# A change to a kernel

A Trainium2 kernel in Tile. Each change is traced through the code before it is run; then its result is given, and at the end why.

## The kernel

This version passes the check below.

~~~python
from contextlib import ExitStack
import concourse.bass as bass
import concourse.tile as tile
from concourse import mybir
from concourse.masks import make_identity
from concourse._compat import with_exitstack
F32 = mybir.dt.float32
F32R = mybir.dt.float32r
BF16 = mybir.dt.bfloat16
U32 = mybir.dt.uint32
AF = mybir.ActivationFunctionType
ALU = mybir.AluOpType
AX = mybir.AxisListType
PSUM = bass.MemoryType.PSUM
P = 128
EPS = 1e-5
CW = 36.0
CS = 44.0
@with_exitstack
def kernel_body(
    ctx: ExitStack,
    tc: tile.TileContext,
    hid: bass.AP,
    hidT: bass.AP,
    vecs: bass.AP,
    wk: bass.AP,
    wv: bass.AP,
    wr: bass.AP,
    wo: bass.AP,
    dw: bass.AP,
    uw: bass.AP,
    out: bass.AP,
):
    nc = tc.nc
    B, T, H = hid.shape
    NC = H // P
    NT = T // P
    EI = uw.shape[0]
    E = dw.shape[1] - EI
    I = EI // E
    NX = 5
    NXB = 6
    groups = [(b, 0, T) for b in range(B)]
    groups[-1:] = [(B - 1, 0, T // 2), (B - 1, T // 2, T)]
    groups[:1] = [(0, 0, T // 2), (0, T // 2, T)]
    nc.scalar.preload_act_table_set("natural_log_exp_and_others")
    const = ctx.enter_context(tc.tile_pool(name="const", bufs=1))
    io = ctx.enter_context(tc.tile_pool(name="io", bufs=1))
    wkp = ctx.enter_context(tc.tile_pool(name="wkv", bufs=2))
    sm = ctx.enter_context(tc.tile_pool(name="small", bufs=2))
    pkv = ctx.enter_context(tc.tile_pool(name="pkv", bufs=2, space=PSUM))
    pz = ctx.enter_context(tc.tile_pool(name="pz", bufs=1, space=PSUM))
    pm = ctx.enter_context(tc.tile_pool(name="pm", bufs=3, space=PSUM))
    vec = const.tile([P, 5, NC], F32)
    nc.sync.dma_start(out=vec, in_=vecs)
    def load_hT(g):
        b, t0, t1 = g
        n = t1 - t0
        ts = []
        for i in range(NC):
            ht = io.tile([P, T + 1], F32, bufs=NC, name="ht")
            nc.sync.dma_start(out=ht[:, 0:n + 1], in_=hidT[b, i * P:(i + 1) * P, t0:t1 + 1])
            ts.append(ht)
        return ts
    class Mix:
        def __init__(self, g):
            self.n = g[2] - g[1]
            self.ht = load_hT(g)
            self.d, self.rec = {}, {}
            self.hl = ({}, {})
        def mix(self, out, i, col):
            n = self.n
            nc.vector.scalar_tensor_tensor(
                out, self.d[i][:, 0:n], vec[:, col, i:i + 1], self.ht[i][:, 0:n], ALU.mult, ALU.add)
        def diff(self, i):
            n = self.n
            d = io.tile([P, T], F32, bufs=NC, name="d")
            nc.vector.tensor_tensor(d[:, 0:n], self.ht[i][:, 1:n + 1], self.ht[i][:, 0:n], ALU.subtract)
            self.d[i] = d
        def rec_part(self, i):
            r = io.tile([P, T], F32, bufs=NC, name="rec")
            self.rec[i] = r[:, 0:self.n]
            self.mix(self.rec[i], i, 4)
        def kv_part(self, q, i):
            n = self.n
            f = wkp.tile([P, T], F32, bufs=2, name="mixf")
            f = f[:, 0:n]
            self.mix(f, i, 2 + q)
            hi = io.tile([P, T], F32R, bufs=NC, name=f"hi{q}")
            nc.scalar.copy(hi[:, 0:n], f)
            lo = io.tile([P, T], F32R, bufs=NC, name=f"lo{q}")
            nc.vector.tensor_tensor(lo[:, 0:n], f, hi[:, 0:n], ALU.subtract)
            self.hl[q][i] = (hi[:, 0:n], lo[:, 0:n])
    mix = Mix(groups[0])
    ident = const.tile([P, P], F32)
    make_identity(nc, ident)
    cw_b = const.tile([P, 1], F32)
    nc.gpsimd.memset(cw_b, CW)
    cs_b = const.tile([P, 1], F32)
    nc.gpsimd.memset(cs_b, CS)
    mhalf = const.tile([P, 1], F32)
    nc.gpsimd.memset(mhalf, -0.5)
    iota = const.tile([P, E], F32)
    for e in range(E):
        nc.gpsimd.memset(iota[:, e:e + 1], float(e))
    whl = {}
    def load_w(w):
        sts = []
        for i in range(NC):
            st = io.tile([P, H], F32, bufs=NXB, name="xt")
            nc.sync.dma_start(out=st, in_=w[i * P:(i + 1) * P, :])
            sts.append(st)
        return sts
    def split_w(nm, st, eng):
        hi = const.tile([P, NC, H], F32R, name=nm + "hi")
        lo = const.tile([P, NC, H], F32R, name=nm + "lo")
        for i in range(NC):
            nc.scalar.copy(hi[:, i, :], st[i])
            eng.tensor_tensor(lo[:, i, :], st[i], hi[:, i, :], ALU.subtract)
        whl[nm] = (hi, lo)
    wr_t = const.tile([P, NC, H], F32)
    for i in range(NC):
        nc.sync.dma_start(out=wr_t[:, i, :], in_=wr[i * P:(i + 1) * P, :])
    st_k = load_w(wk)
    st_v = load_w(wv)
    dE = const.tile([P, NC], F32)
    nc.scalar.activation(dE, vec[:, 0, :], AF.Exp)
    ndE = const.tile([P, NC], F32)
    nc.gpsimd.tensor_scalar(ndE, dE, -1.0, None, ALU.mult)
    cwf = const.tile([P, NC], F32)
    nc.gpsimd.tensor_scalar(cwf, vec[:, 1, :], -1.0, CW, ALU.mult, ALU.add)
    def split_mm(ps, wname, hl, c):
        whi, wlo = whl[wname]
        last = 3 * NC - 1
        j = 0
        cs = slice(c * P, (c + 1) * P)
        for i in range(NC):
            h, l = hl[i]
            for w, x in ((whi, h), (whi, l), (wlo, h)):
                nc.tensor.matmul(ps, lhsT=w[:, i, cs], rhs=x, start=j == 0, stop=j == last)
                j += 1
    carry = {}
    class Unit:
        def __init__(self, g, mix, c):
            self.mix, self.c = mix, c
            self.t0 = g[1]
            self.n = g[2] - g[1]
            self.more = g[2] < T
            self.ns = self.n + 1 if self.more else self.n
            self.cr = carry.get(c)
            if self.more:
                carry[c] = sm.tile([P, 3], F32, bufs=NC + 1, name="carry")
        def key(self):
            n, ns, c = self.n, self.ns, self.c
            kp = pkv.tile([P, T], F32, name="kp")[:, 0:n]
            split_mm(kp, "k", self.mix.hl[0], c)
            mt = wkp.tile([P, T], F32, bufs=1, name="mt")
            if self.t0 == 0:
                nc.gpsimd.memset(mt[:, 0:1], -1e38)
                m0 = -1e38
            else:
                m0 = self.cr[:, 0:1]
                nc.gpsimd.tensor_copy(mt[:, 0:1], m0)
            nc.vector.tensor_tensor_scan(
                mt[:, 1:ns], ndE[:, c:c + 1].to_broadcast([P, ns - 1]), kp[:, 0:ns - 1],
                m0, ALU.add, ALU.max)
            x = wkp.tile([P, 3, T], F32, bufs=NX, name="x")
            self.x = x[:, :, 0:n]
            self.u = self.x[:, 2, :]
            nc.vector.tensor_tensor(self.u, kp, mt[:, 0:n], ALU.subtract)
            if self.more:
                nc.gpsimd.tensor_copy(carry[c][:, 0:1], mt[:, n:n + 1])
        def weights(self):
            c, u, x = self.c, self.u, self.x
            nc.scalar.activation(x[:, 0, :], u, AF.Relu, bias=dE[:, c:c + 1])
            nc.scalar.activation(x[:, 1, :], u, AF.Relu, bias=ndE[:, c:c + 1], scale=-1.0)
            nc.scalar.activation(x[:, 0:2, :], x[:, 0:2, :], AF.Exp, scale=-1.0)
            nc.scalar.activation(x[:, 2, :], u, AF.Relu, bias=cwf[:, c:c + 1], scale=-1.0)
            nc.scalar.activation(x[:, 2, :], x[:, 2, :], AF.Exp, scale=-1.0, bias=cw_b)
        def rec(self):
            n, c = self.n, self.c
            cs = slice(c * P, (c + 1) * P)
            zp = pz.tile([P, T], F32, name="zp")[:, 0:n]
            for i in range(NC):
                nc.tensor.matmul(zp, lhsT=wr_t[:, i, cs], rhs=self.mix.rec[i],
                                 start=i == 0, stop=i == NC - 1)
            z = wkp.tile([P, T], F32, bufs=NC, name="z")[:, 0:n]
            nc.scalar.activation(z, zp, AF.Relu, bias=cs_b)
            nc.scalar.activation(z, z, AF.Exp, scale=-1.0, bias=cs_b)
            nc.scalar.activation(z, z, AF.Ln, bias=1.0)
            self.z = z
        def val(self, yh, yl):
            n, ns, c, z = self.n, self.ns, self.c, self.z
            vp = pkv.tile([P, T], F32, name="vp")[:, 0:n]
            split_mm(vp, "v", self.mix.hl[1], c)
            x = self.x
            sd = wkp.tile([P, 2, T], F32, name="sd")
            if self.t0 == 0:
                nc.gpsimd.memset(sd[:, :, 0:1], 0.0)
                s0 = (0.0, 0.0)
            else:
                s0 = (self.cr[:, 1:2], self.cr[:, 2:3])
                nc.gpsimd.tensor_copy(sd[:, :, 0], self.cr[:, 1:3])
            den, num = sd[:, 0, 0:n], sd[:, 1, 0:n]
            nc.vector.tensor_tensor_scan(
                sd[:, 0, 1:ns], x[:, 0, 0:ns - 1], x[:, 1, 0:ns - 1], s0[0], ALU.mult, ALU.add)
            nc.vector.tensor_tensor(den, den, x[:, 2, :], ALU.add)
            nc.scalar.activation(den, den, AF.Ln)
            nc.vector.tensor_tensor(
                x[:, 1:3, :], x[:, 1:3, :], vp.unsqueeze(1).to_broadcast([P, 2, n]), ALU.mult)
            nc.vector.tensor_tensor_scan(
                sd[:, 1, 1:ns], x[:, 0, 0:ns - 1], x[:, 1, 0:ns - 1], s0[1], ALU.mult, ALU.add)
            if self.more:
                nc.gpsimd.tensor_copy(carry[c][:, 1:3], sd[:, :, n])
            nc.vector.tensor_tensor(z, z, den, ALU.add)
            nc.scalar.activation(z, z, AF.Exp, scale=-1.0)
            nc.vector.tensor_tensor(num, num, x[:, 2, :], ALU.add)
            nc.vector.tensor_tensor(num, num, z, ALU.mult)
            nc.scalar.copy(yh[:, c, 0:n], num)
            nc.vector.tensor_tensor(yl[:, c, 0:n], num, yh[:, c, 0:n], ALU.subtract)
    def add_norm(xt, ps):
        st = sm.tile([P, 5], F32, bufs=6, name="ln")
        tot, nm, sq, r, nb = (st[:, i:i + 1] for i in range(5))
        nc.vector.scalar_tensor_tensor(xt, ps, 1.0, xt, ALU.mult, ALU.add, accum_out=tot)
        nc.gpsimd.tensor_scalar(nm, tot, -1.0 / H, None, ALU.mult)
        junk = wkp.tile([P, H], BF16, bufs=1, name="junk")
        nc.scalar.activation(junk, xt, AF.Square, bias=nm, accum_out=sq)
        nc.gpsimd.tensor_scalar(sq, sq, 1.0 / H, EPS, ALU.mult, ALU.add)
        nc.gpsimd.tensor_tensor(r, sq, mhalf, ALU.pow)
        nc.gpsimd.tensor_tensor(nb, nm, r, ALU.mult)
        nc.scalar.activation(xt, xt, AF.Identity, scale=r, bias=nb)
    class Post:
        def __init__(self, g, yh, yl, tiles):
            self.b, self.t0 = g[0], g[1]
            self.yh, self.yl, self.tiles = yh, yl, tiles
            self.k = len(tiles)
            self.x = []
            for j in tiles:
                xt = io.tile([P, H], F32, bufs=NXB, name="xt")
                t = self.t0 + j * P
                nc.sync.dma_start(out=xt, in_=hid[self.b, t:t + P, :])
                self.x.append(xt)
        def proj(self):
            whi, wlo = whl["o"]
            for xt, j in zip(self.x, self.tiles):
                ps = pm.tile([P, H], F32, name="pm")
                ts = slice(j * P, (j + 1) * P)
                n = 0
                for i in range(NC):
                    for w, y in ((whi, self.yh), (whi, self.yl), (wlo, self.yh)):
                        nc.tensor.matmul(ps, lhsT=y[:, i, ts], rhs=w[:, i, :],
                                         start=n == 0, stop=n == 3 * NC - 1)
                        n += 1
                add_norm(xt, ps)
        def down(self):
            k = self.k
            hp = pm.tile([P, 2, EI + E], F32, name="pm")[:, 0:k, :]
            for q, xt in enumerate(self.x):
                tp = pm.tile([P, NC, P], F32, name="pm")
                for i in range(NC):
                    nc.tensor.transpose(tp[:, i, :], xt[:, i * P:(i + 1) * P], ident)
                xT = wkp.tile([P, NC, P], F32, bufs=2, name="xT")
                nc.scalar.copy(xT, tp)
                for i in range(NC):
                    nc.tensor.matmul(hp[:, q, :], lhsT=xT[:, i, :], rhs=dw_t[:, i, :],
                                     start=i == 0, stop=i == NC - 1)
            lg = sm.tile([P, 2, E], F32, name="lg")[:, 0:k, :]
            mx = sm.tile([P, 2], F32, name="mx")[:, 0:k]
            nc.vector.tensor_reduce(mx, hp[:, :, EI:EI + E], AX.X, ALU.max)
            nc.vector.tensor_tensor(lg, hp[:, :, EI:EI + E],
                                    mx.unsqueeze(2).to_broadcast([P, k, E]), ALU.subtract)
            nc.scalar.activation(lg, lg, AF.Exp)
            s = wkp.tile([P, 2, EI], F32, bufs=2, name="sg")[:, 0:k, :]
            hh = hp[:, :, 0:EI]
            nc.scalar.activation(s, hh, AF.Relu, bias=cs_b)
            nc.scalar.activation(s, s, AF.Exp, scale=-1.0, bias=cs_b)
            nc.scalar.activation(s, s, AF.Ln, bias=1.0)
            nc.scalar.activation(s, s, AF.Exp, scale=-1.0)
            nc.vector.tensor_reduce(mx, lg, AX.X, ALU.add)
            nc.vector.reciprocal(mx, mx)
            nc.gpsimd.tensor_tensor(lg, lg, mx.unsqueeze(2).to_broadcast([P, k, E]), ALU.mult)
            m8 = sm.tile([P, 2, 8], F32, name="m8")
            i8 = sm.tile([P, 2, 8], U32, name="i8")
            for q in range(k):
                nc.vector.max(m8[:, q, :], lg[:, q, :])
                nc.vector.max_index(i8[:, q, :], m8[:, q, :], lg[:, q, :])
            fi = sm.tile([P, 2, 2], F32, name="fi")[:, 0:k, :]
            nc.gpsimd.tensor_copy(fi, i8[:, 0:k, 0:2])
            g = sm.tile([P, 2, 2, E], F32, name="g")[:, :, 0:k, :]
            nc.vector.tensor_tensor(
                g, iota.unsqueeze(1).unsqueeze(1).to_broadcast([P, 2, k, E]),
                fi.rearrange("p t q -> p q t").unsqueeze(3).to_broadcast([P, 2, k, E]),
                ALU.is_equal)
            gs = sm.tile([P, 2, E], F32, name="gs")[:, 0:k, :]
            nc.gpsimd.tensor_tensor(gs, g[:, 0], g[:, 1], ALU.add)
            nc.gpsimd.tensor_tensor(lg, lg, gs, ALU.mult)
            nc.vector.tensor_tensor(s, s, hh, ALU.mult)
            sv = s.rearrange("p t (e i) -> p (t e) i", e=E)
            nc.vector.tensor_tensor(
                sv, sv,
                lg.rearrange("p t e -> p (t e)").unsqueeze(2).to_broadcast([P, k * E, I]),
                ALU.mult)
            ap_ = pm.tile([P, 2, P], F32, name="pm")
            for q in range(k):
                nc.tensor.transpose(ap_[:, q, :], s[:, q, :], ident)
            self.aT = wkp.tile([P, 2, P], F32, bufs=2, name="aT")
            nc.scalar.copy(self.aT[:, 0:k, :], ap_[:, 0:k, :])
        def up(self):
            for q, (xt, j) in enumerate(zip(self.x, self.tiles)):
                ps = pm.tile([P, H], F32, name="pm")
                nc.tensor.matmul(ps, lhsT=self.aT[:, q, :], rhs=uw_t, start=True, stop=True)
                add_norm(xt, ps)
                t = self.t0 + j * P
                nc.sync.dma_start(out=out[self.b, t:t + P, :], in_=xt)
    def plan(posts):
        steps = [[], [], [], []]
        for i, p in enumerate(posts):
            for j, f in enumerate(("proj", "down", "up")):
                steps[i + j].append((p, f))
        return steps
    for i in range(NC):
        mix.diff(i)
        mix.rec_part(i)
    split_w("k", st_k, nc.vector)
    for i in range(NC):
        mix.kv_part(0, i)
    split_w("v", st_v, nc.gpsimd)
    split_w("o", load_w(wo), nc.gpsimd)
    dw_t = const.tile([P, NC, EI + E], F32)
    nc.sync.dma_start(out=dw_t, in_=dw.rearrange("(i p) o -> p i o", p=P))
    uw_t = const.tile([P, H], F32)
    nc.sync.dma_start(out=uw_t, in_=uw)
    prev = []
    for gi, g in enumerate(groups):
        nt = (g[2] - g[1]) // P
        nxt = groups[gi + 1] if gi + 1 < len(groups) else None
        units = [Unit(g, mix, c) for c in range(NC)]
        for c in range(NC):
            if gi == 0:
                units[c].rec()
                units[c].key()
            else:
                units[c].key()
                units[c].rec()
            units[c].weights()
            mix.kv_part(1, c)
        yh = io.tile([P, NC, T], F32R, bufs=1, name="yh")
        yl = io.tile([P, NC, T], F32R, bufs=1, name="yl")
        if nxt:
            mixn = Mix(nxt)
        posts = [Post(*p) for p in prev]
        steps = [[getattr(p, f) for p, f in st] for st in plan(posts)]
        for c in range(NC):
            for f in steps[c]:
                f()
            units[c].val(yh, yl)
            if nxt:
                mixn.diff(c)
                mixn.kv_part(0, c)
                mixn.rec_part(c)
        if nxt:
            mix = mixn
        prev = [(g, yh, yl, list(range(j, min(j + 2, nt)))) for j in range(0, nt, 2)]
    posts = [Post(g, yh, yl, [j]) for j in range(nt)]
    for f in ("proj", "down", "up"):
        for p in posts:
            getattr(p, f)()
_OUTS = [((8, 512, 512), 'float32')]
def kernel(**inputs):
    import numpy as _np
    import concourse.bacc as _bacc
    import concourse.tile as _tile
    from concourse import mybir as _mybir
    from concourse.bass_utils import run_bass_kernel_spmd as _run
    x = {k.replace("L0_attn_", "").replace("L0_ffn_", ""): _np.asarray(v) for k, v in inputs.items()}
    B, T, H = x["hidden"].shape
    E, I = x["down_w"].shape[:2]
    hT = _np.zeros((B, H, T + 1), x["hidden"].dtype)
    hT[:, :, 1:] = x["hidden"].transpose(0, 2, 1)
    vecs = _np.stack([x[n].reshape(H // 128, 128) for n in (
        "time_decay", "time_first", "time_mix_key", "time_mix_value", "time_mix_receptance")])
    feed = {
        "hid": x["hidden"],
        "hidT": hT,
        "vecs": vecs.transpose(2, 0, 1),
        "wk": x["Wk"], "wv": x["Wv"], "wr": x["Wr"], "wo": x["Wo"],
        "dw": _np.concatenate([x["down_w"].reshape(E * I, H).T, x["router_w"].T], axis=1),
        "uw": x["up_w"].transpose(0, 2, 1).reshape(E * I, H),
    }
    nc = _bacc.Bacc("TRN2", target_bir_lowering=False, num_devices=1)
    arrays, args = {}, []
    for name, a in feed.items():
        a = _np.ascontiguousarray(a)
        arrays[f"in_{name}_dram"] = a
        args.append(nc.dram_tensor(f"in_{name}_dram", a.shape, _mybir.dt.from_np(a.dtype), kind="ExternalInput").ap())
    for i, (shape, dtype) in enumerate(_OUTS):
        dt = _mybir.dt.from_np(_np.dtype(dtype))
        args.append(nc.dram_tensor(f"out_{i}_dram", shape, dt, kind="ExternalOutput").ap())
    with _tile.TileContext(nc) as tc:
        kernel_body(tc, *args)
    r = _run(nc, [arrays], core_ids=[0])
    return r.results[0]["out_0_dram"]
~~~

## The check

Each version is built for the chip and then run in the instruction-level simulator with its race detector on. The run must end, and the outputs must be finite and agree with the reference within bounds. A version can fail by a data race, a semaphore race, a deadlock, NaN or inf, wrong values, a read of memory that it has not written, or a refusal by the build. The simulator fills memory that was never written with NaN and refuses most reads of bytes that still belong to an earlier tile. Tile gives a tile its slot at its first write; tiles of one tag take their slots in the order in which the code first writes them, while other ready work may be reordered; a deadlock over slots is found when the kernel is built.

## Change 1, to the kernel above

~~~diff
--- before.py
+++ after.py
@@ -16,6 +16,33 @@
 EPS = 1e-5
 CW = 36.0
 CS = 44.0
+ECW = 4.31123154711519523e15
+ECS = 1.28516001143593082e19
+PLAN = {
+    "load": (-1.00, 0.02),
+    "diff": (-0.60, 0.20),
+    "keymix": (-0.58, 0.20),
+    "recmix": (-0.56, 0.10),
+    "valmix": (0.05, 0.20),
+    "key": (0.00, 0.10),
+    "weights": (0.02, 0.10),
+    "rec": (0.05, 0.10),
+    "val": (0.42, 0.14),
+    "den": (0.40, 0.14),
+    "ev": (0.44, 0.14),
+    "y": (0.46, 0.14),
+    "res": (0.80, 0.02),
+    "proj": (1.40, 0.05),
+    "down": (1.55, 0.10),
+    "gate": (1.56, 0.10),
+    "mid": (1.58, 0.10),
+    "up": (1.65, 0.05),
+}
+NATIVE = 4
+NX = 5
+NXB = 6
+SPLIT_FIRST = (256, 256)
+SPLIT_LAST = (256, 256)
 @with_exitstack
 def kernel_body(
     ctx: ExitStack,
@@ -34,15 +61,9 @@
     nc = tc.nc
     B, T, H = hid.shape
     NC = H // P
-    NT = T // P
     EI = uw.shape[0]
     E = dw.shape[1] - EI
     I = EI // E
-    NX = 5
-    NXB = 6
-    groups = [(b, 0, T) for b in range(B)]
-    groups[-1:] = [(B - 1, 0, T // 2), (B - 1, T // 2, T)]
-    groups[:1] = [(0, 0, T // 2), (0, T // 2, T)]
     nc.scalar.preload_act_table_set("natural_log_exp_and_others")
     const = ctx.enter_context(tc.tile_pool(name="const", bufs=1))
     io = ctx.enter_context(tc.tile_pool(name="io", bufs=1))
@@ -53,49 +74,8 @@
     pm = ctx.enter_context(tc.tile_pool(name="pm", bufs=3, space=PSUM))
     vec = const.tile([P, 5, NC], F32)
     nc.sync.dma_start(out=vec, in_=vecs)
-    def load_hT(g):
-        b, t0, t1 = g
-        n = t1 - t0
-        ts = []
-        for i in range(NC):
-            ht = io.tile([P, T + 1], F32, bufs=NC, name="ht")
-            nc.sync.dma_start(out=ht[:, 0:n + 1], in_=hidT[b, i * P:(i + 1) * P, t0:t1 + 1])
-            ts.append(ht)
-        return ts
-    class Mix:
-        def __init__(self, g):
-            self.n = g[2] - g[1]
-            self.ht = load_hT(g)
-            self.d, self.rec = {}, {}
-            self.hl = ({}, {})
-        def mix(self, out, i, col):
-            n = self.n
-            nc.vector.scalar_tensor_tensor(
-                out, self.d[i][:, 0:n], vec[:, col, i:i + 1], self.ht[i][:, 0:n], ALU.mult, ALU.add)
-        def diff(self, i):
-            n = self.n
-            d = io.tile([P, T], F32, bufs=NC, name="d")
-            nc.vector.tensor_tensor(d[:, 0:n], self.ht[i][:, 1:n + 1], self.ht[i][:, 0:n], ALU.subtract)
-            self.d[i] = d
-        def rec_part(self, i):
-            r = io.tile([P, T], F32, bufs=NC, name="rec")
-            self.rec[i] = r[:, 0:self.n]
-            self.mix(self.rec[i], i, 4)
-        def kv_part(self, q, i):
-            n = self.n
-            f = wkp.tile([P, T], F32, bufs=2, name="mixf")
-            f = f[:, 0:n]
-            self.mix(f, i, 2 + q)
-            hi = io.tile([P, T], F32R, bufs=NC, name=f"hi{q}")
-            nc.scalar.copy(hi[:, 0:n], f)
-            lo = io.tile([P, T], F32R, bufs=NC, name=f"lo{q}")
-            nc.vector.tensor_tensor(lo[:, 0:n], f, hi[:, 0:n], ALU.subtract)
-            self.hl[q][i] = (hi[:, 0:n], lo[:, 0:n])
-    mix = Mix(groups[0])
     ident = const.tile([P, P], F32)
     make_identity(nc, ident)
-    cw_b = const.tile([P, 1], F32)
-    nc.gpsimd.memset(cw_b, CW)
     cs_b = const.tile([P, 1], F32)
     nc.gpsimd.memset(cs_b, CS)
     mhalf = const.tile([P, 1], F32)
@@ -103,121 +83,176 @@
     iota = const.tile([P, E], F32)
     for e in range(E):
         nc.gpsimd.memset(iota[:, e:e + 1], float(e))
-    whl = {}
-    def load_w(w):
-        sts = []
-        for i in range(NC):
-            st = io.tile([P, H], F32, bufs=NXB, name="xt")
-            nc.sync.dma_start(out=st, in_=w[i * P:(i + 1) * P, :])
-            sts.append(st)
-        return sts
-    def split_w(nm, st, eng):
-        hi = const.tile([P, NC, H], F32R, name=nm + "hi")
-        lo = const.tile([P, NC, H], F32R, name=nm + "lo")
-        for i in range(NC):
-            nc.scalar.copy(hi[:, i, :], st[i])
-            eng.tensor_tensor(lo[:, i, :], st[i], hi[:, i, :], ALU.subtract)
-        whl[nm] = (hi, lo)
-    wr_t = const.tile([P, NC, H], F32)
-    for i in range(NC):
-        nc.sync.dma_start(out=wr_t[:, i, :], in_=wr[i * P:(i + 1) * P, :])
-    st_k = load_w(wk)
-    st_v = load_w(wv)
     dE = const.tile([P, NC], F32)
     nc.scalar.activation(dE, vec[:, 0, :], AF.Exp)
     ndE = const.tile([P, NC], F32)
     nc.gpsimd.tensor_scalar(ndE, dE, -1.0, None, ALU.mult)
     cwf = const.tile([P, NC], F32)
     nc.gpsimd.tensor_scalar(cwf, vec[:, 1, :], -1.0, CW, ALU.mult, ALU.add)
-    def split_mm(ps, wname, hl, c):
+    whl = {}
+    def load_w(w, chunks=range(NC)):
+        sts = []
+        for i in chunks:
+            st = io.tile([P, H], F32, bufs=NXB, name="xt")
+            nc.sync.dma_start(out=st, in_=w[i * P:(i + 1) * P, :])
+            sts.append(st)
+        return sts
+    def split_w(nm, sts, eng):
+        hi = const.tile([P, len(sts), H], F32R, name=nm + "hi")
+        lo = const.tile([P, len(sts), H], F32R, name=nm + "lo")
+        for i, st in enumerate(sts):
+            nc.scalar.copy(hi[:, i, :], st)
+            eng.tensor_tensor(lo[:, i, :], st, hi[:, i, :], ALU.subtract)
+        whl[nm] = (hi, lo)
+    def split_mm(ps, wname, hl, c, start=True, stop=True):
         whi, wlo = whl[wname]
-        last = 3 * NC - 1
+        last = 3 * len(hl) - 1
         j = 0
         cs = slice(c * P, (c + 1) * P)
-        for i in range(NC):
-            h, l = hl[i]
+        for i, (h, l) in enumerate(hl):
             for w, x in ((whi, h), (whi, l), (wlo, h)):
-                nc.tensor.matmul(ps, lhsT=w[:, i, cs], rhs=x, start=j == 0, stop=j == last)
+                nc.tensor.matmul(ps, lhsT=w[:, i, cs], rhs=x,
+                                 start=start and j == 0, stop=stop and j == last)
                 j += 1
     carry = {}
-    class Unit:
-        def __init__(self, g, mix, c):
-            self.mix, self.c = mix, c
-            self.t0 = g[1]
-            self.n = g[2] - g[1]
-            self.more = g[2] < T
+    class Group:
+        def __init__(self, b, t0, t1):
+            self.b, self.t0, self.t1 = b, t0, t1
+            self.n = t1 - t0
+            self.more = t1 < T
             self.ns = self.n + 1 if self.more else self.n
+            self.ht, self.d, self.rc, self.rs = {}, {}, {}, {}
+            self.hl = ({}, {})
+            self.x, self.z, self.vp, self.sd = {}, {}, {}, {}
+        def load(self, p):
+            n = self.n
+            ht = io.tile([P, 2, T + 1], F32, bufs=2, name="ht")
+            nc.sync.dma_start(
+                out=ht[:, :, 0:n + 1],
+                in_=hidT[self.b, 2 * p * P:2 * (p + 1) * P, self.t0:self.t1 + 1].rearrange(
+                    "(i p) t -> p i t", p=P))
+            self.ht[p] = ht
+        def diff(self, p):
+            n = self.n
+            d = io.tile([P, 2, T], F32, bufs=2, name="d")
+            self.d[p] = d[:, :, 0:n]
+            nc.vector.tensor_tensor(self.d[p], self.ht[p][:, :, 1:n + 1], self.ht[p][:, :, 0:n],
+                                    ALU.subtract)
+        def mix(self, out, i, col):
+            nc.vector.scalar_tensor_tensor(
+                out, self.d[i // 2][:, i % 2, :], vec[:, col, i:i + 1],
+                self.ht[i // 2][:, i % 2, 0:self.n], ALU.mult, ALU.add)
+        def split(self, chunks, col, name, bufs):
+            n, w = self.n, len(chunks)
+            f = wkp.tile([P, 2, T], F32, bufs=1, name="mixf")
+            f = f[:, 0:w, 0:n]
+            for q, i in enumerate(chunks):
+                self.mix(f[:, q, :], i, col)
+            hi = io.tile([P, w, T], F32R, bufs=bufs, name=name + "h")
+            hi = hi[:, :, 0:n]
+            nc.scalar.copy(hi, f)
+            lo = io.tile([P, w, T], F32R, bufs=bufs, name=name + "l")
+            lo = lo[:, :, 0:n]
+            nc.vector.tensor_tensor(lo, f, hi, ALU.subtract)
+            return [(hi[:, q, :], lo[:, q, :]) for q in range(w)]
+        def keymix(self, p):
+            self.hl[0][p] = self.split((2 * p, 2 * p + 1), 2, "key", 2)
+        def valmix(self, p):
+            self.hl[1][p] = self.split((2 * p, 2 * p + 1), 3, "val", 2)
+        def recmix(self, i):
+            if i < NATIVE:
+                r = io.tile([P, T], F32, bufs=NATIVE, name="rec")
+                self.rc[i] = r[:, 0:self.n]
+                self.mix(self.rc[i], i, 4)
+            else:
+                self.rs[i], = self.split((i,), 4, "rec", NC - NATIVE)
+        def key(self, c):
+            n, ns = self.n, self.ns
+            kp = pkv.tile([P, T], F32, name="kp")[:, 0:n]
+            split_mm(kp, "k", self.hl[0][0] + self.hl[0][1], c)
+            mt = wkp.tile([P, T], F32, bufs=1, name="mt")
             self.cr = carry.get(c)
-            if self.more:
-                carry[c] = sm.tile([P, 3], F32, bufs=NC + 1, name="carry")
-        def key(self):
-            n, ns, c = self.n, self.ns, self.c
-            kp = pkv.tile([P, T], F32, name="kp")[:, 0:n]
-            split_mm(kp, "k", self.mix.hl[0], c)
-            mt = wkp.tile([P, T], F32, bufs=1, name="mt")
             if self.t0 == 0:
                 nc.gpsimd.memset(mt[:, 0:1], -1e38)
                 m0 = -1e38
             else:
-                m0 = self.cr[:, 0:1]
+                m0 = carry[c][:, 0:1]
                 nc.gpsimd.tensor_copy(mt[:, 0:1], m0)
             nc.vector.tensor_tensor_scan(
                 mt[:, 1:ns], ndE[:, c:c + 1].to_broadcast([P, ns - 1]), kp[:, 0:ns - 1],
                 m0, ALU.add, ALU.max)
             x = wkp.tile([P, 3, T], F32, bufs=NX, name="x")
-            self.x = x[:, :, 0:n]
-            self.u = self.x[:, 2, :]
-            nc.vector.tensor_tensor(self.u, kp, mt[:, 0:n], ALU.subtract)
+            self.x[c] = x[:, :, 0:n]
+            nc.vector.tensor_tensor(self.x[c][:, 2, :], kp, mt[:, 0:n], ALU.subtract)
             if self.more:
-                nc.gpsimd.tensor_copy(carry[c][:, 0:1], mt[:, n:n + 1])
-        def weights(self):
-            c, u, x = self.c, self.u, self.x
+                cr = sm.tile([P, 1], F32, bufs=NC + 1, name="carrym")
+                nc.gpsimd.tensor_copy(cr, mt[:, n:n + 1])
+                carry[c] = cr
+        def weights(self, c):
+            x = self.x[c]
+            u = x[:, 2, :]
             nc.scalar.activation(x[:, 0, :], u, AF.Relu, bias=dE[:, c:c + 1])
             nc.scalar.activation(x[:, 1, :], u, AF.Relu, bias=ndE[:, c:c + 1], scale=-1.0)
-            nc.scalar.activation(x[:, 0:2, :], x[:, 0:2, :], AF.Exp, scale=-1.0)
-            nc.scalar.activation(x[:, 2, :], u, AF.Relu, bias=cwf[:, c:c + 1], scale=-1.0)
-            nc.scalar.activation(x[:, 2, :], x[:, 2, :], AF.Exp, scale=-1.0, bias=cw_b)
-        def rec(self):
-            n, c = self.n, self.c
+            nc.scalar.activation(u, u, AF.Relu, bias=cwf[:, c:c + 1], scale=-1.0)
+            nc.scalar.activation(x, x, AF.Exp, scale=-1.0)
+        def rec(self, c):
+            n = self.n
             cs = slice(c * P, (c + 1) * P)
             zp = pz.tile([P, T], F32, name="zp")[:, 0:n]
-            for i in range(NC):
-                nc.tensor.matmul(zp, lhsT=wr_t[:, i, cs], rhs=self.mix.rec[i],
+            for i in range(NATIVE):
+                nc.tensor.matmul(zp, lhsT=wr_t[:, i, cs], rhs=self.rc[i],
                                  start=i == 0, stop=i == NC - 1)
+            if NATIVE < NC:
+                split_mm(zp, "r", [self.rs[i] for i in range(NATIVE, NC)], c, start=NATIVE == 0)
             z = wkp.tile([P, T], F32, bufs=NC, name="z")[:, 0:n]
             nc.scalar.activation(z, zp, AF.Relu, bias=cs_b)
-            nc.scalar.activation(z, z, AF.Exp, scale=-1.0, bias=cs_b)
-            nc.scalar.activation(z, z, AF.Ln, bias=1.0)
-            self.z = z
-        def val(self, yh, yl):
-            n, ns, c, z = self.n, self.ns, self.c, self.z
-            vp = pkv.tile([P, T], F32, name="vp")[:, 0:n]
-            split_mm(vp, "v", self.mix.hl[1], c)
-            x = self.x
+            nc.scalar.activation(z, z, AF.Exp, scale=-1.0)
+            nc.scalar.activation(z, z, AF.Ln, scale=ECS, bias=1.0)
+            self.z[c] = z
+        def val(self, c):
+            self.vp[c] = pkv.tile([P, T], F32, name="vp")[:, 0:self.n]
+            split_mm(self.vp[c], "v", self.hl[1][0] + self.hl[1][1], c)
+        def den(self, c):
+            n, ns, x = self.n, self.ns, self.x[c]
             sd = wkp.tile([P, 2, T], F32, name="sd")
+            self.sd[c] = sd
             if self.t0 == 0:
                 nc.gpsimd.memset(sd[:, :, 0:1], 0.0)
-                s0 = (0.0, 0.0)
+                s0 = 0.0
             else:
-                s0 = (self.cr[:, 1:2], self.cr[:, 2:3])
-                nc.gpsimd.tensor_copy(sd[:, :, 0], self.cr[:, 1:3])
-            den, num = sd[:, 0, 0:n], sd[:, 1, 0:n]
+                s0 = carry[c, "s"][:, 0:1]
+                nc.gpsimd.tensor_copy(sd[:, :, 0], carry[c, "s"])
             nc.vector.tensor_tensor_scan(
-                sd[:, 0, 1:ns], x[:, 0, 0:ns - 1], x[:, 1, 0:ns - 1], s0[0], ALU.mult, ALU.add)
-            nc.vector.tensor_tensor(den, den, x[:, 2, :], ALU.add)
+                sd[:, 0, 1:ns], x[:, 0, 0:ns - 1], x[:, 1, 0:ns - 1], s0, ALU.mult, ALU.add)
+            if self.more:
+                self.cs = sm.tile([P, 2], F32, bufs=NC + 1, name="carrys")
+                nc.gpsimd.tensor_copy(self.cs[:, 0:1], sd[:, 0, n:n + 1])
+            den = sd[:, 0, 0:n]
+            nc.vector.scalar_tensor_tensor(den, x[:, 2, :], ECW, den, ALU.mult, ALU.add)
             nc.scalar.activation(den, den, AF.Ln)
+        def ev(self, c):
+            n, ns, x, sd = self.n, self.ns, self.x[c], self.sd[c]
             nc.vector.tensor_tensor(
-                x[:, 1:3, :], x[:, 1:3, :], vp.unsqueeze(1).to_broadcast([P, 2, n]), ALU.mult)
+                x[:, 1:3, :], x[:, 1:3, :],
+                self.vp[c].unsqueeze(1).to_broadcast([P, 2, n]), ALU.mult)
+            s0 = 0.0 if self.t0 == 0 else carry[c, "s"][:, 1:2]
             nc.vector.tensor_tensor_scan(
-                sd[:, 1, 1:ns], x[:, 0, 0:ns - 1], x[:, 1, 0:ns - 1], s0[1], ALU.mult, ALU.add)
+                sd[:, 1, 1:ns], x[:, 0, 0:ns - 1], x[:, 1, 0:ns - 1], s0, ALU.mult, ALU.add)
             if self.more:
-                nc.gpsimd.tensor_copy(carry[c][:, 1:3], sd[:, :, n])
+                nc.gpsimd.tensor_copy(self.cs[:, 1:2], sd[:, 1, n:n + 1])
+                carry[c, "s"] = self.cs
+        def y(self, c):
+            n, x, z = self.n, self.x[c], self.z[c]
+            if c == 0:
+                self.yh = io.tile([P, NC, T], F32R, bufs=1, name="yh")
+                self.yl = io.tile([P, NC, T], F32R, bufs=1, name="yl")
+            den, num = self.sd[c][:, 0, 0:n], self.sd[c][:, 1, 0:n]
             nc.vector.tensor_tensor(z, z, den, ALU.add)
             nc.scalar.activation(z, z, AF.Exp, scale=-1.0)
-            nc.vector.tensor_tensor(num, num, x[:, 2, :], ALU.add)
+            nc.vector.scalar_tensor_tensor(num, x[:, 2, :], ECW, num, ALU.mult, ALU.add)
             nc.vector.tensor_tensor(num, num, z, ALU.mult)
-            nc.scalar.copy(yh[:, c, 0:n], num)
-            nc.vector.tensor_tensor(yl[:, c, 0:n], num, yh[:, c, 0:n], ALU.subtract)
+            nc.scalar.copy(self.yh[:, c, 0:n], num)
+            nc.vector.tensor_tensor(self.yl[:, c, 0:n], num, self.yh[:, c, 0:n], ALU.subtract)
     def add_norm(xt, ps):
         st = sm.tile([P, 5], F32, bufs=6, name="ln")
         tot, nm, sq, r, nb = (st[:, i:i + 1] for i in range(5))
@@ -230,52 +265,47 @@
         nc.gpsimd.tensor_tensor(nb, nm, r, ALU.mult)
         nc.scalar.activation(xt, xt, AF.Identity, scale=r, bias=nb)
     class Post:
-        def __init__(self, g, yh, yl, tiles):
-            self.b, self.t0 = g[0], g[1]
-            self.yh, self.yl, self.tiles = yh, yl, tiles
+        def __init__(self, g, tiles):
+            self.g, self.tiles = g, tiles
             self.k = len(tiles)
-            self.x = []
-            for j in tiles:
-                xt = io.tile([P, H], F32, bufs=NXB, name="xt")
-                t = self.t0 + j * P
-                nc.sync.dma_start(out=xt, in_=hid[self.b, t:t + P, :])
-                self.x.append(xt)
-        def proj(self):
+            self.x = {}
+        def res(self, q):
+            xt = io.tile([P, H], F32, bufs=NXB, name="xt")
+            t = self.g.t0 + self.tiles[q] * P
+            nc.sync.dma_start(out=xt, in_=hid[self.g.b, t:t + P, :])
+            self.x[q] = xt
+        def proj(self, q):
             whi, wlo = whl["o"]
-            for xt, j in zip(self.x, self.tiles):
-                ps = pm.tile([P, H], F32, name="pm")
-                ts = slice(j * P, (j + 1) * P)
-                n = 0
-                for i in range(NC):
-                    for w, y in ((whi, self.yh), (whi, self.yl), (wlo, self.yh)):
-                        nc.tensor.matmul(ps, lhsT=y[:, i, ts], rhs=w[:, i, :],
-                                         start=n == 0, stop=n == 3 * NC - 1)
-                        n += 1
-                add_norm(xt, ps)
+            j = self.tiles[q]
+            ps = pm.tile([P, H], F32, name="pm")
+            ts = slice(j * P, (j + 1) * P)
+            n = 0
+            for i in range(NC):
+                for w, y in ((whi, self.g.yh), (whi, self.g.yl), (wlo, self.g.yh)):
+                    nc.tensor.matmul(ps, lhsT=y[:, i, ts], rhs=w[:, i, :],
+                                     start=n == 0, stop=n == 3 * NC - 1)
+                    n += 1
+            add_norm(self.x[q], ps)
         def down(self):
-            k = self.k
-            hp = pm.tile([P, 2, EI + E], F32, name="pm")[:, 0:k, :]
-            for q, xt in enumerate(self.x):
+            self.hp = pm.tile([P, 2, EI + E], F32, name="pm")[:, 0:self.k, :]
+            for q in range(self.k):
+                xt = self.x[q]
                 tp = pm.tile([P, NC, P], F32, name="pm")
                 for i in range(NC):
                     nc.tensor.transpose(tp[:, i, :], xt[:, i * P:(i + 1) * P], ident)
                 xT = wkp.tile([P, NC, P], F32, bufs=2, name="xT")
                 nc.scalar.copy(xT, tp)
                 for i in range(NC):
-                    nc.tensor.matmul(hp[:, q, :], lhsT=xT[:, i, :], rhs=dw_t[:, i, :],
+                    nc.tensor.matmul(self.hp[:, q, :], lhsT=xT[:, i, :], rhs=dw_t[:, i, :],
                                      start=i == 0, stop=i == NC - 1)
+        def gate(self):
+            k, hp = self.k, self.hp
             lg = sm.tile([P, 2, E], F32, name="lg")[:, 0:k, :]
             mx = sm.tile([P, 2], F32, name="mx")[:, 0:k]
             nc.vector.tensor_reduce(mx, hp[:, :, EI:EI + E], AX.X, ALU.max)
             nc.vector.tensor_tensor(lg, hp[:, :, EI:EI + E],
                                     mx.unsqueeze(2).to_broadcast([P, k, E]), ALU.subtract)
             nc.scalar.activation(lg, lg, AF.Exp)
-            s = wkp.tile([P, 2, EI], F32, bufs=2, name="sg")[:, 0:k, :]
-            hh = hp[:, :, 0:EI]
-            nc.scalar.activation(s, hh, AF.Relu, bias=cs_b)
-            nc.scalar.activation(s, s, AF.Exp, scale=-1.0, bias=cs_b)
-            nc.scalar.activation(s, s, AF.Ln, bias=1.0)
-            nc.scalar.activation(s, s, AF.Exp, scale=-1.0)
             nc.vector.tensor_reduce(mx, lg, AX.X, ALU.add)
             nc.vector.reciprocal(mx, mx)
             nc.gpsimd.tensor_tensor(lg, lg, mx.unsqueeze(2).to_broadcast([P, k, E]), ALU.mult)
@@ -294,77 +324,91 @@
             gs = sm.tile([P, 2, E], F32, name="gs")[:, 0:k, :]
             nc.gpsimd.tensor_tensor(gs, g[:, 0], g[:, 1], ALU.add)
             nc.gpsimd.tensor_tensor(lg, lg, gs, ALU.mult)
+            self.lg = lg
+        def mid(self):
+            k = self.k
+            s = wkp.tile([P, 2, EI], F32, bufs=2, name="sg")[:, 0:k, :]
+            hh = self.hp[:, :, 0:EI]
+            nc.scalar.activation(s, hh, AF.Relu, bias=cs_b)
+            nc.scalar.activation(s, s, AF.Exp, scale=-1.0)
+            nc.scalar.activation(s, s, AF.Ln, scale=ECS, bias=1.0)
+            nc.scalar.activation(s, s, AF.Exp, scale=-1.0)
             nc.vector.tensor_tensor(s, s, hh, ALU.mult)
             sv = s.rearrange("p t (e i) -> p (t e) i", e=E)
             nc.vector.tensor_tensor(
                 sv, sv,
-                lg.rearrange("p t e -> p (t e)").unsqueeze(2).to_broadcast([P, k * E, I]),
+                self.lg.rearrange("p t e -> p (t e)").unsqueeze(2).to_broadcast([P, k * E, I]),
                 ALU.mult)
             ap_ = pm.tile([P, 2, P], F32, name="pm")
             for q in range(k):
                 nc.tensor.transpose(ap_[:, q, :], s[:, q, :], ident)
             self.aT = wkp.tile([P, 2, P], F32, bufs=2, name="aT")
             nc.scalar.copy(self.aT[:, 0:k, :], ap_[:, 0:k, :])
-        def up(self):
-            for q, (xt, j) in enumerate(zip(self.x, self.tiles)):
-                ps = pm.tile([P, H], F32, name="pm")
-                nc.tensor.matmul(ps, lhsT=self.aT[:, q, :], rhs=uw_t, start=True, stop=True)
-                add_norm(xt, ps)
-                t = self.t0 + j * P
-                nc.sync.dma_start(out=out[self.b, t:t + P, :], in_=xt)
-    def plan(posts):
-        steps = [[], [], [], []]
-        for i, p in enumerate(posts):
-            for j, f in enumerate(("proj", "down", "up")):
-                steps[i + j].append((p, f))
-        return steps
-    for i in range(NC):
-        mix.diff(i)
-        mix.rec_part(i)
+        def up(self, q):
+            xt = self.x[q]
+            ps = pm.tile([P, H], F32, name="pm")
+            nc.tensor.matmul(ps, lhsT=self.aT[:, q, :], rhs=uw_t, start=True, stop=True)
+            add_norm(xt, ps)
+            t = self.g.t0 + self.tiles[q] * P
+            nc.sync.dma_start(out=out[self.g.b, t:t + P, :], in_=xt)
+    cuts = [(b, 0, T) for b in range(B)]
+    def cut(b, sizes):
+        at = [sum(sizes[:i]) for i in range(len(sizes) + 1)]
+        return [(b, s, e) for s, e in zip(at, at[1:])]
+    cuts[-1:] = cut(B - 1, SPLIT_LAST)
+    cuts[:1] = cut(0, SPLIT_FIRST)
+    steps = []
+    start = 0.0
+    for gi, (b, t0, t1) in enumerate(cuts):
+        g = Group(b, t0, t1)
+        unit = g.n / T
+        nt = g.n // P
+        def at(name, k, fn, *a):
+            first, step = PLAN[name]
+            steps.append((start + unit * (first + step * k), len(steps), fn, a))
+        for p in range(NC // 2):
+            for nm in ("load", "diff", "keymix", "valmix"):
+                at(nm, p, getattr(g, nm), p)
+        for c in range(NC):
+            for nm in ("recmix", "key", "weights", "rec", "val", "den", "ev", "y"):
+                at(nm, c, getattr(g, nm), c)
+        w = 2 if gi + 1 < len(cuts) else 1
+        for j in range(0, nt, w):
+            p = Post(g, list(range(j, j + w)))
+            for q in range(w):
+                at("res", j + q, p.res, q)
+                at("proj", j + q, p.proj, q)
+                at("up", j + q, p.up, q)
+            for nm in ("down", "gate", "mid"):
+                at(nm, j / 2, getattr(p, nm))
+        start += unit
+    steps.sort(key=lambda s: s[:2])
+    first = [s for s in steps if s[0] < 0]
+    rest = steps[len(first):]
+    for s in first:
+        if s[2].__name__ == "load":
+            s[2](*s[3])
+    wr_t = const.tile([P, NATIVE, H], F32, name="wr_t")
+    for i in range(NATIVE):
+        nc.sync.dma_start(out=wr_t[:, i, :], in_=wr[i * P:(i + 1) * P, :])
+    st_k = load_w(wk)
+    for s in first:
+        if s[2].__name__ in ("diff", "recmix"):
+            s[2](*s[3])
     split_w("k", st_k, nc.vector)
-    for i in range(NC):
-        mix.kv_part(0, i)
-    split_w("v", st_v, nc.gpsimd)
+    for s in first:
+        if s[2].__name__ not in ("load", "diff", "recmix"):
+            s[2](*s[3])
+    split_w("v", load_w(wv), nc.gpsimd)
+    if NATIVE < NC:
+        split_w("r", load_w(wr, range(NATIVE, NC)), nc.gpsimd)
     split_w("o", load_w(wo), nc.gpsimd)
     dw_t = const.tile([P, NC, EI + E], F32)
     nc.sync.dma_start(out=dw_t, in_=dw.rearrange("(i p) o -> p i o", p=P))
     uw_t = const.tile([P, H], F32)
     nc.sync.dma_start(out=uw_t, in_=uw)
-    prev = []
-    for gi, g in enumerate(groups):
-        nt = (g[2] - g[1]) // P
-        nxt = groups[gi + 1] if gi + 1 < len(groups) else None
-        units = [Unit(g, mix, c) for c in range(NC)]
-        for c in range(NC):
-            if gi == 0:
-                units[c].rec()
-                units[c].key()
-            else:
-                units[c].key()
-                units[c].rec()
-            units[c].weights()
-            mix.kv_part(1, c)
-        yh = io.tile([P, NC, T], F32R, bufs=1, name="yh")
-        yl = io.tile([P, NC, T], F32R, bufs=1, name="yl")
-        if nxt:
-            mixn = Mix(nxt)
-        posts = [Post(*p) for p in prev]
-        steps = [[getattr(p, f) for p, f in st] for st in plan(posts)]
-        for c in range(NC):
-            for f in steps[c]:
-                f()
-            units[c].val(yh, yl)
-            if nxt:
-                mixn.diff(c)
-                mixn.kv_part(0, c)
-                mixn.rec_part(c)
-        if nxt:
-            mix = mixn
-        prev = [(g, yh, yl, list(range(j, min(j + 2, nt)))) for j in range(0, nt, 2)]
-    posts = [Post(g, yh, yl, [j]) for j in range(nt)]
-    for f in ("proj", "down", "up"):
-        for p in posts:
-            getattr(p, f)()
+    for s in rest:
+        s[2](*s[3])
 _OUTS = [((8, 512, 512), 'float32')]
 def kernel(**inputs):
     import numpy as _np
~~~

### Trace

1. Hunks in order.
   - Constants: `ECW`, `ECS`, `PLAN`, `NATIVE = 4`, and splits of 256+256.
   - `cw_b`, the old `Mix` and the old `Unit` go.
   - `load_w`/`split_w`/`split_mm` take lists.
   - `Group` brings paired tiles: `ht` [P,2,513] bufs 2, `d` [P,2,512] bufs 2, `mixf` [P,2,512] bufs 1, key/val h and l bufs 2, and split carries `carrym`/`carrys`.
   - The Exp biases move into `scale=ECS` and a multiply by `ECW`.
   - `Post` is cut into res/proj/down/gate/mid/up.
   - The nested issue loop becomes a list sorted by `start + unit * (first + step * k)`.

2. Space, with B=8, T=H=512, NC=4, EI=128, E=8 (the `max` of 8 and the [P,2,P] transpose fit this). Sizes are per partition in bytes, rounded to 32.
   - const: 800 small + 8192 `wr_t` + 49152 for the six hi/lo tiles + 2176 + 2048 = 62368.
   - io: `ht` 8256, `d` 8192, key/val 32768, `rec` 8192, `xt` 12288, `yh`/`yl` 16384 = 86080.
   - wkp: 4096+2048+30720+8192+8192+1024+4096+2048+2048 = 62464.
   - small: about 1408.
   - The total is 212320 against about 208 KiB. The old version differs by +64 for `ht`, +32 for `cw_b` and −160 for the second carry tag, so it held 212256. The 64-byte growth leaves about 500.
   - PSUM: pkv 2 tags × 2, pz 1, pm 3 = 8 banks, unchanged.

3. Arithmetic. `exp(CW - r)` becomes `ECW * exp(-r)`, and e^36 = 4.311e15 matches. `Ln(ECS*z + 1)` with e^44 = 1.285e19 matches the old bias form. With r = relu(CW − first − u), a large r makes exp(−r) tiny. Nothing here is certain to fail. The immediates are ordinary fp32.

4. Producers before readers, group 0 (start 0, unit 0.5).
   - diff: −0.30, −0.20. recmix: −0.28, −0.23, −0.18, −0.13. keymix: −0.29, −0.19. All are in `first`, and `diff` precedes the `recmix` that uses it.
   - valmix: 0.025, 0.125. den 0.20, val 0.21, ev 0.22, y 0.23 for c=0; `self.vp[c]` is set before `ev`.
   - `self.cs` is made in den(c) at 0.20+0.07c and consumed in ev(c) at 0.22+0.07c, before den(c+1). The shared attribute is not overwritten early.
   - `carry[c, "s"]` for c=3 is set at 0.43, and group 1's den begins at 0.5+0.20 = 0.70.
   - Naming is sound here.

5. Do the half-length groups and the full-length ones interleave in bufs=2 tags? Starts are g0 0.0, g1 0.5, g2 1.0 (unit 1), g3 2.0. Loads:
   - g0: −0.50, −0.49.
   - g1: 0.5+0.5·(−1.00) = 0.0, and 0.5+0.5·(−0.98) = 0.01.
   - g2: 1.0−1.00 = 0.0, and 0.02.
   
   The tie at 0.0 is broken by `len(steps)`, so g1 p0 comes before g2 p0. The first-write order of tag `ht` is therefore g0.0, g0.1, g1.0, g2.0, g1.1, g2.1. Group 2's first pair goes ahead of group 1's second.

6. Slots of `ht`, two of them. g0.0 and g0.1 fill both. Their last reader is `valmix` (0.025 and 0.125), because `mix` reads `self.ht[i // 2]`. Then g1.0 and g2.0 take the slots. g1.1 needs g1.0 or g2.0 released. g1.0's last reader is g1 valmix p0 at 0.5+0.5·0.05 = 0.525. g2.0's is g2 valmix p0 at 1.05.

7. Can g1 valmix p0 run before g1.1 is loaded? Its data (`ht` g1.0, `d` g1.0) is there. But it writes `f = wkp.tile([P, 2, T], F32, bufs=1, name="mixf")`. The `mixf` order around it is g1 keymix p0 (0.21), g1 keymix p1 (0.5+0.5·(−0.38) = 0.31), g2 keymix p0 (0.42), g1 valmix p0 (0.525). Tiles of one tag are first written in code order, so g1 valmix p0 must follow g1 keymix p1. That keymix reads `self.ht[1]`, which is g1.1. The chain is: g1.1 load → slot of g1.0 → g1 valmix p0 → `mixf` → g1 keymix p1 → g1.1 load. It closes on itself. The other slot does not open it: g2.0 is held until g2 valmix p0, whose `mixf` is later still.

8. Does reordering of ready work help? No instruction of the cycle is ever ready, and the tag order is fixed.

9. Second place, tag `d`, bufs 2. First writes are g0 (−0.30, −0.20), g1 (0.20, 0.30), g2 p0 (1.0−0.60 = 0.40), g2 p1 (0.60). g2.0's `d` needs g1.0's or g1.1's slot, released by g1 valmix at 0.525 or 0.625. But g2 keymix p0 at 0.42 stands before g1 valmix p0 in `mixf`, and it reads `d` of g2. That is a second cycle, independent of the `ht` tie.

10. Steady state, g2 to g3: valmix at 1.05, 1.25; g3 load at 1.00, 1.02; g3 diff at 1.40, 1.60. g3.0's load waits for g2 valmix p0, and the keymix order has already passed (0.42, 0.62). This opens normally. At the end, g7 valmix is at 6.05, 6.25, with g8 load at 6.50 and diff at 6.70. g8 valmix is at 7.025 and 7.125, with g9 load at 7.00, 7.01 and diff at 7.20. These are clear. The fault sits only at the short-to-long boundary g1 → g2, where g2's lead is measured in full units while g1 runs from 0.5 to 1.0.

11. Weight staging: `xt` bufs 6 takes four wk tiles, then four wv and four wo, each released by `split_w`. `res` for group 0 begins at 0.40, after all of them. No hold-up.

12. Weighing. Space, names and constants close. Steps 6–7 and 9 give two slot cycles, certain on every schedule since they rest on tag order and on each tile's full set of readers. Such a cycle is met while the kernel is built, ahead of any value being computed. The forecast is a deadlock over slots.

Verdict before the run: it deadlocks (chance of passing: 4 in 100).

### Result

The version deadlocked.

~~~text
DeadlockException: Deadlock detected!
Tile mt_562 (needed by I-563, InstTensorCopy from kernel.py::180) is waiting for a slot of tag 'mt' (without tag= or offset=, a tile's tag is its name) of pool 'wkv' (bufs=1); all of that tag's slots are held by mt_522.
Tile ht_224 (needed by I-225, InstDMACopy from kernel.py::130) is waiting for a slot of tag 'ht' (without tag= or offset=, a tile's tag is its name) of pool 'io' (bufs=2); all of that tag's slots are held by ht_216, ht_218.
Tile zp_571 (needed by I-572, InstMatmult from kernel.py::203) is waiting for a slot of tag 'zp' (without tag= or offset=, a tile's tag is its name) of pool 'pz' (bufs=1); all of that tag's slots are held by zp_538.
Tile kp_580 (needed by I-581, InstMatmult from kernel.py::114) is waiting for a slot of tag 'kp' (without tag= or offset=, a tile's tag is its name) of pool 'pkv' (bufs=2); all of that tag's slots are held by kp_509, kp_549.
Tile sd_828 (needed by I-829, InstTensorCopy from kernel.py::224) is waiting for a slot of tag 'sd' (without tag= or offset=, a tile's tag is its name) of pool 'wkv' (bufs=2); all of that tag's slots are held by sd_682, sd_734.
Tile xt_1798 (needed by I-1799, InstDMACopy from kernel.py::275) is waiting for a slot of tag 'xt' (without tag= or offset=, a tile's tag is its name) of pool 'io' (bufs=6); all of that tag's slots are held by xt_1268, xt_1275, xt_1290, xt_1294, xt_866, xt_873.
If the tiles on a line above must be live at the same time, raise bufs= for their tag or give some of them another tag.
  line 443, in kernel: with _tile.TileContext(nc) as tc:
~~~

## Trying a fix

Steps 6 to 9 found this: `ht_224` waits for `ht_216` and `ht_218`, held in bufs=2 by readers behind `mixf`. Group 2 multiplies its negative offsets by 1, though group 1 lasts only 0.5. Scaling that lead by the shorter neighbouring unit cures both cycles without more space.

~~~diff
--- before.py
+++ after.py
@@ -360,4 +360,5 @@
     steps = []
     start = 0.0
+    lead = 1.0
     for gi, (b, t0, t1) in enumerate(cuts):
         g = Group(b, t0, t1)
@@ -366,5 +367,6 @@
         def at(name, k, fn, *a):
             first, step = PLAN[name]
-            steps.append((start + unit * (first + step * k), len(steps), fn, a))
+            span = min(unit, lead) if first < 0 else unit
+            steps.append((start + span * (first + step * k), len(steps), fn, a))
         for p in range(NC // 2):
             for nm in ("load", "diff", "keymix", "valmix"):
@@ -383,4 +385,5 @@
                 at(nm, j / 2, getattr(p, nm))
         start += unit
+        lead = unit
     steps.sort(key=lambda s: s[:2])
     first = [s for s in steps if s[0] < 0]
~~~

Group 2 now loads at 0.50 and 0.51 and runs `diff` at 0.70 and 0.80, behind group 1's loads and its `valmix` at 0.525 and 0.625. Its `recmix` steps, 0.72 to 0.87, still follow their `diff`. Space is unchanged. Group 8's `y` at 7.23 waits for group 7's `proj` at 7.55, which needs nothing from it. The tight total of 212320 bytes and values not yet computed remain the risks. Chance of passing: 87 in 100.

The patched version passed the check.

The run confirms that the build no longer deadlocks and the outputs agree; it was not made on a chip. The patch cures the fault for the check. What it gives up is half of group 2's lead: its loads move from 0.00 and 0.02 to 0.50 and 0.51, and its mixing steps follow group 1's `valmix`. The loads still stand before that `valmix` in the list, and wait for the slots that it frees. Groups 8 and 9 keep their times. No run separated the two cycles, and speed was not timed.

## Why change 1 failed

The check's text gives the rule: tiles of one tag are first written in code order, so at least one of the slots that a tile waits for must have a last reader that does not stand behind a step that needs the waiting tile. The `mixf` link is derived from the code. The second cycle, through `d`, falls under the same rule.

Before the change, `mixn = Mix(nxt)` stood after the loop that called `mix.kv_part(1, c)` for every chunk. The last readers of `ht` and `d` were thus issued before the next group's loads, whatever the group's length.

On a chip. The build stops while the instructions are being ordered, so no program exists and nothing reaches a chip.

On a chip. The build stops while the instructions are being ordered, so no program exists and nothing reaches a chip.

The trace in hindsight. Steps 5 to 7 decided it: the write order g1.0, g2.0, g1.1 and the closure through `mixf` hold. The result settles the `ht` cycle. It does not show step 9's second cycle, which follows from the code but was not run by itself. The patched version lacks both, because it scales all of group 2's negative offsets: its first `diff` moves to 0.70 and its first `keymix` to 0.71, after 0.625. Moving only the loads, to just behind group 1's, would have left the second cycle and one through `ht` too: group 2's first `keymix` at 0.42 would still take `mixf` before the `valmix` steps that free the slots it needs. Step 2's EI and E rest on shapes not printed, without bearing on the verdict.

To carry over. When a loop nest becomes a list sorted by computed times, and groups differ in length, write out the first-write order of each tag wherever the steps of two groups overlap, above all across a short-to-long boundary. Then check, for each tile that waits for a slot, that at least one holder's last reader does not stand behind a step that needs the waiting tile, whether through its data or through the order of any other tag.
